# A change to a kernel

A Trainium2 kernel in raw Bass. Each change is traced through the code before it is run; then its result is given, and at the end why.

## The kernel

This version passes the check below. Parts that the changes do not touch are left out, as marked.

~~~python
from contextlib import ExitStack
import concourse.bass as bass
from concourse import mybir
F32 = mybir.dt.float32
F32R = mybir.dt.float32r
I32 = mybir.dt.int32
ALU = mybir.AluOpType
ACT = mybir.ActivationFunctionType
AXIS = mybir.AxisListType
HEADS = 8
PATCH = 16
HIDDEN = 512
TOP_K = 2
TICKS = 64
CHUNKS = 4
TILES = 4
# ... lines 17 to 23 left out
        self.before, self.first, self.each = before, first, each
# ... lines 25 to 55 left out
def build(nc, x, txt, tok_w, tok_b, cls_tok, pos_emb, w_qkv, b_qkv, w_proj, b_proj, gate_w, w13, w2, norm_w, out):
    B, C, IMG, _ = x.shape
    TXT, D = txt.shape[1:]
    GRID = IMG // PATCH
    IMG_T = GRID * GRID + 1
    S = IMG_T + TXT
    N = B * S
    E = gate_w.shape[0]
    CAP = -(-5 * TOP_K * N // (4 * E))
    D0, D1 = split(D)
# ... lines 66 to 69 left out
    SP = S + 1
    ROWS = S * HEADS
    W = HEADS * D
    ROW = D + 1 + E + 1
    TM = -(-CAP // (CHUNKS * TILES))
    TM += TM % 2
    SLOTS = CHUNKS * TILES * TM
    CN = TILES * TM
    HT = HIDDEN // 128
    ADDED = 16 * TILES * CHUNKS // 2
    KP = C * PATCH * PATCH
    KT = KP // 128
    SEQS = min(B, 16)
    RT = B // SEQS
    IR = SEQS * GRID
# ... lines 85 to 88 left out
    images_rows = nc.dram_tensor("images_rows", (B, IMG_T, D), F32, kind="Internal").ap()
# ... lines 90 to 92 left out
    with persistent:
        def sb(name, shape, dt=F32, at=None):
            return (at or persistent).enter_context(nc.sbuf_tensor(name, shape, dt))
        def sem(name):
            return persistent.enter_context(nc.semaphore(name))
        bank = [persistent.enter_context(nc.psum_tensor(f"bank{n}", [128, 512], F32)) for n in range(8)]
# ... lines 99 to 101 left out
        ident = sb("ident", [128, 128])
        earlier = sb("earlier", [T0, T0])
        ones = sb("ones", [T0, T0])
        expert_no = sb("expert_no", [T0, 2, E])
        slot_base = sb("slot_base", [T0, 2, E])
        dump_row = sb("dump_row", [T0, 2, TOP_K])
        real = sb("real", [T0, 2, 1])
# ... lines 109 to 132 stand in the diff
        def sa(name, shape, dt=F32):
            return sb(name, shape, dt, attention)
        wq_h = sa("wq_h", [128, 3 * W], F32R)
        wq_l = sa("wq_l", [128, 3 * W], F32R)
        wq_hl = sa("wq_hl", [128, 3 * W], F32R)
        wq_hb = sa("wq_hb", [128, 3 * W], F32R)
        wp_h = sa("wp_h", [128, HEADS, D], F32R)
        wp_l = sa("wp_l", [128, HEADS, D], F32R)
        wp_hl = sa("wp_hl", [128, HEADS, D], F32R)
        proj_bias = sa("proj_bias", [T0, D])
        gate_t = sa("gate_t", [128, 2, E])
# ... lines 144 to 163 stand in the diff
        q_l1 = sa("q_l1", [64, ROWS + 1], F32R)
# ... lines 165 to 171 left out
        v_l = sa("v_l", [T0, HEADS, 2, D], F32R)
        v_out = sa("v_out", [T0, 4, 2 * D])
        probs = sa("probs", [T0, 3, 2, SP])
        pt2_h = sa("pt2_h", [T0, 2, 2, SP], F32R)
        pt2_l = sa("pt2_l", [T0, 2, 2, SP], F32R)
        xt_h = sa("xt_h", [128, 2, SP], F32R)
        xt_l = sa("xt_l", [128, SP], F32R)
        xt_l1 = sa("xt_l1", [128, SP], F32R)
        h_in = sa("h_in", [T0, 2, D])
        h_res = sa("h_res", [T0, 2, D])
        x_norm = sa("x_norm", [T0, 2, D + D1])
        h_mid = sa("h_mid", [T0, 2, D])
        z_row = sa("z_row", [T0, 2, ROW])
# ... lines 185 to 198 left out
        base = sa("base", [T0, E])
# ... lines 200 to 203 left out
        experts = ExitStack()
        def se(name, shape, dt=F32):
            return sb(name, shape, dt, experts)
# ... lines 207 to 211 left out
        down_l = se("down_l", [128, HT, D], F32R)
        zs_in = se("zs_in", [TM, CHUNKS, TILES, ROW])
        zs = se("zs", [TM, 2, TILES, D + D1])
        zst_h = se("zst_h", [128, 2, 2, CN], F32R)
        zst_l = se("zst_l", [128, 2, 2, CN], F32R)
        silu = se("silu", [128, HT, CN])
        act = se("act", [128, 2, HT, CN])
# ... lines 219 to 224 stand in the diff
        h_loaded = sem("h_loaded")
# ... lines 226 to 263 left out
        ew_full = sem("ew_full")
# ... lines 265 to 270 stand in the diff
        zt_full = sem("zt_full")
# ... lines 272 to 280 left out
        y_added = [sem(f"y_added{n}") for n in range(2)]
        block = persistent.enter_context(nc.Block())
        def load_tokens(eng, dst, b, signal):
            eng.dma_start(dst[0:IMG_T, 0, :], images_rows[b]).then_inc(signal, 16)
# ... lines 285 to 304 left out
        def carried(eng, row, carrier):
            cell = 1
            def wait(signal, value):
                nonlocal cell
                eng.wait_ge(signal, value)
                if not isinstance(value, int):
                    at = TICKS * row + cell
                    carrier(tick[0:1, at:at + 1])
                    cell += 1
            return wait
        def step_counter(eng, signal, wait=None):
            class Steps:
# ... lines 317 to 319 left out
                def __call__(self, ins, carry=False):
                    self.n += 1
                    ins.then_inc(signal, 1)
                    (wait if wait and carry else eng.wait_ge)(signal, self.start + self.n)
            return Steps()
        @block.sync
        def _(sp):
            def load_w(dst, src, third, signal):
                if third == 2:
                    sp.dma_start(dst, src).then_inc(signal, 16)
                    return
                to = dst.rearrange("p (n c) -> p n c", c=2 * D)
                of = src.rearrange("p (n k d) -> p n k d", k=2, d=D)
# ... lines 333 to 338 stand in the diff
                sp.dma_start(gate_t[:, 0, :], gate_cols[0:128, :]).then_inc(const_loaded, 16)
                sp.dma_start(gate_t[0:D1, 1, :], gate_cols[128:D, :]).then_inc(const_loaded, 16)
                norm_c = norm_w.rearrange("e d -> d e")
# ... lines 342 to 390 stand in the diff
                return rows[t * T0:t * T0 + (T1 if t else T0), c * 2 * D:(c + 1) * 2 * D]
# ... lines 392 to 406 left out
            def turn(i, part):
# ... lines 408 to 414 left out
                if part != "last":
                    for loaded in v_loaded:
                        sp.wait_ge(loaded, i * 32 + 32)
# ... lines 418 to 423 left out
                if part != "last":
# ... lines 425 to 431 stand in the diff
            store_v(0, 0, "before", 1)
            double_q(0, "before")
            def load_expert(e):
                rows = w13[e].rearrange("(t p) d -> p t d", p=128)
                sp.dma_start(up_raw[:, :, 0:D], rows).then_inc(ew_loaded, 16)
                sp.dma_start(up_raw[:, :, D:], rows[:, :, 128:D]).then_inc(ew_loaded, 16)
                sp.dma_start(down_raw[:, 0, :], w2[e, 0:128, :]).then_inc(ew_loaded, 16)
                sp.dma_start(down_raw[0:D1, 1, :], w2[e, 128:D, :]).then_inc(ew_loaded, 16)
            def load_z(e, chunks):
                for c in chunks:
                    src = slot_rows[bass.ds(e * SLOTS + c * CN, CN), :].rearrange("(t p) d -> p t d", p=TM)
                    sp.dma_start(zs_in[:, c, :, :], src).then_inc(z_loaded[c], 16)
# ... lines 444 to 453 left out
            def turn3(e):
                sp.wait_ge(ew_full, e * 6 + 6)
                load_expert(e + 1)
                for c in range(CHUNKS):
                    sp.wait_ge(y_ready, e * CHUNKS + (c + 1))
                    sp.wait_ge(tokens_read, e * CHUNKS + (c + 1))
# ... lines 460 to 463 left out
            for added in y_added:
                sp.wait_ge(added, ADDED * E)
        @block.gpsimd
        def _(pool):
            wait = carried(pool, 0, lambda to: nc.gpsimd.tensor_tensor(to, tick[0:1, 0:1], tick[0:1, 0:1], ALU.add))
            step = step_counter(pool, pool_step, wait)
            nc.gpsimd.memset(ident[:], 0.0).then_inc(const_made, 1)
# ... lines 471 to 477 stand in the diff
            nc.gpsimd.affine_select(out=earlier[:], in_=earlier[:], compare_op=ALU.is_gt, fill=0.0, base=0,
                                    pattern=[[1, T0]], channel_multiplier=-1).then_inc(const_ready, 1)
            nc.gpsimd.affine_select(out=real[:], in_=real[:], compare_op=ALU.is_gt, fill=0.0, base=S,
                                    pattern=[[-T0, 2], [0, 1]], channel_multiplier=-1).then_inc(const_ready, 1)
            nc.gpsimd.memset(ones[:], 1.0).then_inc(const_ready, 1)
            nc.gpsimd.memset(minus_half[:], -0.5).then_inc(const_ready, 1)
            nc.gpsimd.iota(expert_no[:], pattern=[[0, 2], [1, E]], base=-E, channel_multiplier=0,
                           allow_small_or_imprecise_dtypes=True).then_inc(const_ready, 1)
            nc.gpsimd.iota(slot_base[:], pattern=[[0, 2], [SLOTS, E]], base=0, channel_multiplier=0,
# ... lines 487 to 511 stand in the diff
                step(nc.gpsimd.tensor_tensor(y, v, minus_half[0:T0, 0:2], ALU.pow))
            def rs_polish(which):
                v, y, t, u = (rs[:, which, k, :] for k in range(4))
                step(nc.gpsimd.tensor_tensor(t, y, y, ALU.mult))
                step(nc.gpsimd.tensor_tensor(t, t, v, ALU.mult), carry=True)
                step(nc.gpsimd.tensor_scalar(u, t, -0.5, 1.5, ALU.mult, ALU.add))
                return nc.gpsimd.tensor_tensor(y, y, u, ALU.mult)
            def v_low(b, n):
                wait(v_high, b * HALF + (n + 1))
                g = slice(2 * n, 2 * n + 2)
                nc.gpsimd.tensor_tensor(v_l[:, g], v_l[:, g].bitcast(F32), v_h[:, g].bitcast(F32), ALU.subtract).then_inc(v_ready, 1)
            def ln1_start(b):
                wait(ln1_stats, b + 1)
# ... lines 525 to 574 left out
            def turn(i, part, start):
# ... lines 576 to 592 left out
                wait(ln2_stats, i + 1)
# ... lines 594 to 597 left out
                        v_low(i + 1, n)
# ... lines 599 to 611 stand in the diff
            step(rs_polish(0))
            for t in range(2):
                ln1_apply(t)
            for n in range(2):
# ... lines 616 to 621 stand in the diff
            at = at + n0 + (LAST - 1) * n_mid
# ... lines 623 to 626 left out
            at += step.n
# ... lines 628 to 638 stand in the diff
                                        ALU.subtract).then_inc(act_low, 1)
            def add_rows(e, c, first):
                if c == 0 and not first:
                    for added in y_added:
                        wait(added, e * ADDED)
                wait(tokens_read, e * CHUNKS + (c + 1))
                wait(y_ready, e * CHUNKS + (c + 1))
                for t in range(TILES):
                    pool.indirect_dma_start(
                        out=out, out_offset=bass.IndirectOffsetOnAxis(ap=token_i[:, c, t:t + 1], axis=0),
# ... lines 649 to 655 stand in the diff
                        add_rows(e, c - 1, first)
                add_rows(e, CHUNKS - 1, first)
            turn3(0, True)
            with pool.Fori(1, E) as e:
                turn3(e, False)
# ... lines 661 to 686 stand in the diff
                a.wait_ge(ring_full, position(part, i, name))
                return ring_bank(part, name)
            def qk_high(i, part, kind, n):
# ... lines 690 to 696 left out
                nc.scalar.copy(r[0:64, 2 * n + 1, :], src[64:128, 2, 0:S]).then_inc(ring_act, 1)
            def xt_high(i, part, b):
                src = use(part, i, ("xt", 0))[:, 0:2 * S].rearrange("p (k s) -> p k s", k=2)
                nc.scalar.copy(xt_h[:, :, 0:S], src).then_inc(ring_act, 1)
# ... lines 701 to 724 left out
            def o_high(i, part, g):
                src = use(part, i, ("pv", g))
                cols = slice(S * g, S * (g + 1))
# ... lines 728 to 735 left out
            def turn(i, part):
# ... lines 737 to 761 left out
                    v_evac(i, part, i + 1, 4)
# ... lines 763 to 769 stand in the diff
            for kind in "qk":
# ... lines 771 to 778 left out
            def up_high(e, u):
                a.wait_ge(ew_full, e * 6 + (u + 1))
                nc.scalar.copy(up_w[:, 2 * u:2 * u + 2], bank[u][:].rearrange("p (r k d) -> p r k d", r=2, k=2)).then_inc(ew_high, 1)
# ... lines 782 to 837 left out
            with a.Fori(1, E - 1) as e:
                turn3(e, True)
            turn3(E - 1, False)
        @block.vector
        def _(v):
# ... lines 843 to 892 stand in the diff
                e = uses.who(name)
# ... lines 894 to 1017 left out
            def turn(i, part, start):
# ... lines 1019 to 1054 left out
                        qk_low(i, part, "k", n)
                route_logits(part, i, i)
# ... lines 1057 to 1063 stand in the diff
            step.turn(at)
# ... lines 1065 to 1098 left out
            v.wait_ge(rows_scattered, 64 * B)
            nc.vector.memset(minus_half[0:1, 2:3], -0.5).then_inc(stage2_done, 1)
            v.wait_ge(stage2_done, 4)
            def z_scale(e, c):
                v.wait_ge(z_loaded[c], e * 16 + 16)
                if not (isinstance(e, int) and e == 0 and c < 2):
                    v.wait_ge(zt_full, e * CHUNKS + (c - 1))
                for t in range(TILES):
                    s_ = zs_in[:, c, t, ROW - 1:ROW]
# ... lines 1108 to 1113 stand in the diff
                    last = nc.vector.scalar_tensor_tensor(zst_l[:, c % 2, k, :], bank[4 + k][:, 0:CN],
                                                          norm_cols[:, k, bass.ds(e, 1)], zst_h[:, c % 2, k, :].bitcast(F32),
                                                          ALU.mult, ALU.subtract)
                last.then_inc(zt_low, 1)
            def gated(e, c, h):
# ... lines 1119 to 1121 left out
                nc.vector.tensor_tensor(act[:, c % 2, h, :], silu[:, h, :], bank[n % 4][:, 0:CN], ALU.mult).then_inc(act_ready, 1)
            def y_rows(e, c, first):
                v.wait_ge(z_weighted, e * CHUNKS + (c + 1))
                if not (first and c < 2):
                    v.wait_ge(y_added[c % 2], e * ADDED + 16 * TILES * (c // 2))
# ... lines 1127 to 1164 left out
            with v.Fori(1, E - 1) as e:
                turn3(e, False, True)
            turn3(E - 1, False, False)
        @block.tensor
        def _(pe):
            def passes(dst, pairs):
# ... lines 1171 to 1203 stand in the diff
            pe.wait_ge(const_loaded, 16 * 6)
# ... lines 1205 to 1227 left out
            def x_side(t=None):
                cols = slice(0, SP) if t is None else slice(t * T0, t * T0 + (T1 if t else T0))
# ... lines 1230 to 1418 left out
            def down(e, c, first):
# ... lines 1420 to 1424 left out
                for t in range(TILES):
                    rows = slice(t * TM, (t + 1) * TM)
                    pairs = []
# ... lines 1428 to 1461 left out
            turn3(0, True, True)
# ... lines 1463 to 1469 stand in the diff
    capacity = -(-5 * TOP_K * tokens // (4 * experts))
    tile = -(-capacity // (CHUNKS * TILES))
    return CHUNKS * TILES * (tile + tile % 2)
def kernel(**inputs):
    import numpy as np
    import concourse.bacc as bacc
    from concourse.bass_utils import run_bass_kernel_spmd
    nc = bacc.Bacc("TRN2", target_bir_lowering=False, num_devices=1)
    arrays, args = {}, []
    for name in _INS:
        a = np.ascontiguousarray(inputs[name])
        arrays[f"in_{name}"] = a
        args.append(nc.dram_tensor(f"in_{name}", a.shape, mybir.dt.from_np(a.dtype), kind="ExternalInput").ap())
    batch, text, width = arrays["in_txt"].shape
    grid = arrays["in_x"].shape[2] // PATCH
    tokens = batch * (grid * grid + 1 + text)
    rows = tokens + slots_of(tokens, arrays["in_L0_ffn_gate_w"].shape[0])
    out = nc.dram_tensor("out_rows", (rows, width), F32, kind="ExternalOutput").ap()
    build(nc, *args, out)
    r = run_bass_kernel_spmd(nc, [arrays], core_ids=[0])
    return r.results[0]["out_rows"][:tokens].reshape(batch, -1, width)
~~~

## The check

Each version is built for the chip and then run in the instruction-level simulator with its race detector on. The run must end, and the outputs must be finite and agree with the reference within bounds. A version can fail by a data race, a semaphore race, a deadlock, NaN or inf, wrong values, a read of memory that it has not written, or a refusal by the build. The simulator fills memory that was never written with NaN and refuses most reads of bytes that still belong to an earlier tile. The race detector takes semaphore waits and drains, with what follows from them, as order. Queue order serves between TensorE's matmuls and transposes, except in the row-tile case below; on another engine it does not order a compute instruction's write after an earlier compute instruction's read, whatever the distance. It also counts as data races, when nothing orders them, two engines on one PSUM bank and 32-partition quadrant, reads included; two matmuls from different row tiles of one tiling mode into one bank and quadrant; and two Pool instructions in which different Q7 cores both read or both write the same 16 partitions, the cores being counted from each operand's start partition. A wait on an engine's compute instruction covers its earlier compute instructions. Most reads of SBUF or PSUM bytes last written under another tensor's name are refused, padding included.

## Change 1, to the kernel above

~~~diff
--- before.py
+++ after.py
@@ -109,24 +109,33 @@
         minus_half = sb("minus_half", [128, 4])
         tick = sb("tick", [1, 3 * TICKS])
         norm_cols = sb("norm_cols", [128, 2, E])
+        tile_first = sb("tile_first", [TM, CHUNKS, TILES])
+        empty_row = sb("empty_row", [TM, ROW])
         const_made = sem("const_made")
         const_ready = sem("const_ready")
         const_loaded = sem("const_loaded")
         slots_cleared = sem("slots_cleared")
-        w_loaded = sem("w_loaded")
+        w_loaded = [sem(f"w_loaded{n}") for n in range(4)]
         w_high = sem("w_high")
         w_low = sem("w_low")
+        w_rows_cleared = sem("w_rows_cleared")
         bias_loaded = sem("bias_loaded")
         bias_high = sem("bias_high")
+        bias_low = sem("bias_low")
+        bias_placed = sem("bias_placed")
+        tok_loaded = sem("tok_loaded")
         images_loaded = sem("images_loaded")
         image_args_loaded = sem("image_args_loaded")
         regrouped = sem("regrouped")
         token_bias = sem("token_bias")
+        tok_full = sem("tok_full")
+        tok_high = sem("tok_high")
+        tok_low = sem("tok_low")
         pt_full = sem("pt_full")
         pt_high = sem("pt_high")
         pt_low = sem("pt_low")
         emb_full = sem("emb_full")
-        emb_free = sem("emb_free")
+        emb_ready = sem("emb_ready")
         emb_stored = sem("emb_stored")
         stage1_done = sem("stage1_done")
         attention = ExitStack()
@@ -144,20 +153,22 @@
         stage1 = ExitStack()
         def s1(name, shape, dt=F32):
             return sb(name, shape, dt, stage1)
-        w_raw = s1("w_raw", [128, 2, W])
+        w_raw = [s1(f"w_raw{n}", [128, 2, W]) for n in range(2)]
         img = s1("img", [IR, C, PY])
         img_grouped = s1("img_grouped", [IR, GRID, KP])
         tok_raw = s1("tok_raw", [128, 2, KP])
         tok_h = s1("tok_h", [128, KT, D], F32R)
         tok_l = s1("tok_l", [128, KT, D], F32R)
-        pt_h = s1("pt_h", [128, KT, IR], F32R)
-        pt_l = s1("pt_l", [128, KT, IR], F32R)
+        pt_h = s1("pt_h", [128, 2, KT, IR], F32R)
+        pt_l = s1("pt_l", [128, 2, KT, IR], F32R)
         pos = s1("pos", [IR, GRID * D])
         tok_bias = s1("tok_bias", [IR, D])
         emb = s1("emb", [IR, GRID, D])
         cls = s1("cls", [B, D])
         cls_pos = s1("cls_pos", [B, D])
-        init_row = s1("init_row", [TM, CHUNKS * TILES, ROW])
+        bias_raw = s1("bias_raw", [W // 128, 2 * D])
+        bias_h = s1("bias_h", [W // 128, 2 * D], F32R)
+        bias_l = s1("bias_l", [W // 128, 2 * D], F32R)
         stage1.close()
         q_h = sa("q_h", [128, 2, ROWS + 1], F32R)
         q_l = sa("q_l", [128, ROWS + 1], F32R)
@@ -219,6 +230,7 @@
         act_h = se("act_h", [128, 2, HT, CN], F32R)
         act_l = se("act_l", [128, 2, HT, CN], F32R)
         y_out = se("y_out", [TM, 2, TILES, D])
+        token_f = se("token_f", [TM, CHUNKS, TILES])
         token_i = se("token_i", [TM, CHUNKS, TILES], I32)
         experts.close()
         pads_ready = sem("pads_ready")
@@ -265,6 +277,7 @@
         ew_high = sem("ew_high")
         ew_low = sem("ew_low")
         z_loaded = [sem(f"z_loaded{n}") for n in range(CHUNKS)]
+        empty_marked = sem("empty_marked")
         tokens_read = sem("tokens_read")
         z_scaled = sem("z_scaled")
         z_weighted = sem("z_weighted")
@@ -333,6 +346,55 @@
                 for k in range(2):
                     sp.dma_start(to[:, :, 128 * k:128 * k + 128], of[:, :, k, 0:128]).then_inc(signal, 16)
                     sp.dma_start(to[:, :, 256 + D1 * k:256 + D1 * k + D1], of[:, :, k, 128:D]).then_inc(signal, 16)
+            sp.dma_start(tok_raw[:, 0, :], tok_w[0:128, :]).then_inc(tok_loaded, 16)
+            sp.dma_start(tok_raw[0:D1, 1, :], tok_w[128:D, :]).then_inc(tok_loaded, 16)
+            def load_images(r):
+                src = x[r * SEQS:(r + 1) * SEQS].rearrange("b c (g y) w -> b g c (y w)", y=PATCH)
+                for s in range(SEQS):
+                    sp.dma_start(img[s * GRID:(s + 1) * GRID, :, :], src[s]).then_inc(images_loaded, 16)
+            def load_third(n):
+                raw = w_raw[n % 2]
+                cols = slice(n * W, (n + 1) * W)
+                load_w(raw[:, 0, :], w_qkv[0:128, cols], n, w_loaded[n])
+                for half in range(2):
+                    load_w(raw[half * D1:(half + 1) * D1, 1, :], w_qkv[128:D, cols], n, w_loaded[n])
+            def store_images(r):
+                sp.wait_ge(emb_ready, GRID * (r + 1))
+                for s in range(SEQS):
+                    dst = images_rows[r * SEQS + s, 1:IMG_T, :].rearrange("(h w) d -> h w d", w=GRID)
+                    sp.dma_start(dst, emb[s * GRID:(s + 1) * GRID, :, :]).then_inc(emb_stored, 16)
+            load_images(0)
+            load_third(0)
+            sp.dma_start(tok_bias[:], tok_b.rearrange("(a d) -> a d", a=1).to_broadcast([IR, D])).then_inc(image_args_loaded, 16)
+            pos_rows = pos_emb[0, 1:IMG_T, :].rearrange("(h w) d -> h (w d)", w=GRID)
+            for s in range(SEQS):
+                sp.dma_start(pos[s * GRID:(s + 1) * GRID, :], pos_rows).then_inc(image_args_loaded, 16)
+            sp.dma_start(cls[:], cls_tok[0].to_broadcast([B, D])).then_inc(image_args_loaded, 16)
+            sp.dma_start(cls_pos[:], pos_emb[0, 0:1, :].to_broadcast([B, D])).then_inc(image_args_loaded, 16)
+            load_third(1)
+            for r in range(1, RT):
+                sp.wait_ge(regrouped, GRID * r)
+                load_images(r)
+            for n in range(3):
+                rows = W // (2 * D)
+                load_w(bias_raw[n * rows:(n + 1) * rows, :], b_qkv[n * W:(n + 1) * W].rearrange("(n c) -> n c", c=2 * D), n, bias_loaded)
+            sp.wait_ge(w_low, 1)
+            load_third(2)
+            sp.wait_ge(token_bias, 2)
+            sp.dma_start(images_rows[:, 0, :], cls[:]).then_inc(emb_stored, 16)
+            for r in range(RT - 1):
+                store_images(r)
+            sp.wait_ge(w_low, 2)
+            wp = w_proj.rearrange("(h d) n -> d h n", d=D)
+            as_heads = w_raw[1][:].rearrange("p a (h n) -> p a h n", h=HEADS)
+            sp.dma_start(as_heads[:, 0], wp[0:128]).then_inc(w_loaded[3], 16)
+            for half in range(2):
+                sp.dma_start(as_heads[half * D1:(half + 1) * D1, 1], wp[128:D]).then_inc(w_loaded[3], 16)
+            sp.wait_ge(w_rows_cleared, 1)
+            sp.wait_ge(bias_high, 1)
+            sp.dma_start(wq_hb[64:65, :].bitcast(F32), bias_h[:].bitcast(F32)).then_inc(bias_placed, 16)
+            sp.wait_ge(bias_low, 1)
+            sp.dma_start(wq_hb[96:97, :].bitcast(F32), bias_l[:].bitcast(F32)).then_inc(bias_placed, 16)
             sp.dma_start(proj_bias[:], b_proj.rearrange("(a d) -> a d", a=1).to_broadcast([T0, D])).then_inc(const_loaded, 16)
             with nc.allow_non_contiguous_dma(reason="few small columns"):
                 gate_cols = gate_w.rearrange("e d -> d e")
@@ -342,49 +404,9 @@
                 sp.dma_start(norm_cols[:, 0, :], norm_c[0:128, :]).then_inc(const_loaded, 16)
                 sp.dma_start(norm_cols[0:D1, 1, :], norm_c[128:D, :]).then_inc(const_loaded, 16)
                 sp.dma_start(norm_cols[D1:2 * D1, 1, :], norm_c[128:D, :]).then_inc(const_loaded, 16)
-            sp.dma_start(tok_raw[:, 0, :], tok_w[0:128, :]).then_inc(image_args_loaded, 16)
-            sp.dma_start(tok_raw[0:D1, 1, :], tok_w[128:D, :]).then_inc(image_args_loaded, 16)
-            sp.dma_start(tok_bias[:], tok_b.rearrange("(a d) -> a d", a=1).to_broadcast([IR, D])).then_inc(image_args_loaded, 16)
-            pos_rows = pos_emb[0, 1:IMG_T, :].rearrange("(h w) d -> h (w d)", w=GRID)
-            for s in range(SEQS):
-                sp.dma_start(pos[s * GRID:(s + 1) * GRID, :], pos_rows).then_inc(image_args_loaded, 16)
-            sp.dma_start(cls[:], cls_tok[0].to_broadcast([B, D])).then_inc(image_args_loaded, 16)
-            sp.dma_start(cls_pos[:], pos_emb[0, 0:1, :].to_broadcast([B, D])).then_inc(image_args_loaded, 16)
-            for r in range(RT):
-                if r:
-                    sp.wait_ge(regrouped, r)
-                for s in range(SEQS):
-                    src = x[r * SEQS + s].rearrange("c (g y) w -> g c (y w)", y=PATCH)
-                    sp.dma_start(img[s * GRID:(s + 1) * GRID, :, :], src).then_inc(images_loaded, 16)
-            for n in range(3):
-                if n:
-                    sp.wait_ge(w_low, n)
-                cols = slice(n * W, (n + 1) * W)
-                load_w(w_raw[:, 0, :], w_qkv[0:128, cols], n, w_loaded)
-                for half in range(2):
-                    load_w(w_raw[half * D1:(half + 1) * D1, 1, :], w_qkv[128:D, cols], n, w_loaded)
-            sp.wait_ge(w_low, 3)
-            wp = w_proj.rearrange("(h d) n -> d h n", d=D)
-            as_heads = w_raw[:].rearrange("p a (h n) -> p a h n", h=HEADS)
-            sp.dma_start(as_heads[:, 0], wp[0:128]).then_inc(w_loaded, 16)
-            for half in range(2):
-                sp.dma_start(as_heads[half * D1:(half + 1) * D1, 1], wp[128:D]).then_inc(w_loaded, 16)
-            sp.wait_ge(w_low, 4)
-            for row in (64, 96):
-                for n in range(2):
-                    load_w(w_raw[row:row + 1, n, :], b_qkv[n * W:(n + 1) * W].rearrange("(a d) -> a d", a=1), n, bias_loaded)
-            sp.wait_ge(bias_high, 2)
-            for row in (64, 96):
-                sp.dma_start(w_raw[row:row + 1, 0, :], b_qkv[2 * W:3 * W].rearrange("(a d) -> a d", a=1)).then_inc(bias_loaded, 16)
-            for r in range(RT):
-                sp.wait_ge(emb_free, GRID * (r + 1))
-                for s in range(SEQS):
-                    dst = images_rows[r * SEQS + s, 1:IMG_T, :].rearrange("(h w) d -> h w d", w=GRID)
-                    sp.dma_start(dst, emb[s * GRID:(s + 1) * GRID, :, :]).then_inc(emb_stored, 16)
-            sp.wait_ge(token_bias, 2)
-            sp.dma_start(images_rows[:, 0, :], cls[:]).then_inc(emb_stored, 16)
+            store_images(RT - 1)
             sp.wait_ge(emb_stored, 16 * (B + 1))
-            sp.wait_ge(slots_cleared, 16 * (E + 1))
+            sp.wait_ge(bias_placed, 32)
             def v_chunk(n):
                 t, c = n // 4, n % 4
                 rows = v_rows.rearrange("(s h) d -> s (h d)", h=HEADS)
@@ -425,7 +447,7 @@
                     double_q(i, part)
                     store_v(i + 1, i, part, 1)
             sp.wait_ge(stage1_done, 4)
-            sp.wait_ge(pads_ready, 1)
+            sp.wait_ge(pads_ready, 2)
             load_tokens(sp, h_in, 0, h_loaded)
             store_v(0, 0, "before", 0)
             load_v(0, 0)
@@ -471,7 +493,7 @@
             nc.gpsimd.memset(earlier[:], 1.0).then_inc(const_made, 1)
             nc.gpsimd.memset(real[:], 1.0).then_inc(const_made, 1)
             nc.gpsimd.memset(tick[:], 0.0).then_inc(const_made, 1)
-            nc.gpsimd.memset(init_row[:], 0.0).then_inc(const_made, 1)
+            nc.gpsimd.memset(empty_row[:], 0.0).then_inc(const_made, 1)
             pool.wait_ge(const_made, 5)
             nc.gpsimd.affine_select(out=ident[:], in_=ident[:], compare_op=ALU.not_equal, fill=1.0, base=0,
                                     pattern=[[-1, 128]], channel_multiplier=1).then_inc(const_ready, 1)
@@ -487,25 +509,20 @@
                            allow_small_or_imprecise_dtypes=True).then_inc(const_ready, 1)
             nc.gpsimd.iota(dump_row[:], pattern=[[2 * T0, 2], [T0, TOP_K]], base=E * SLOTS, channel_multiplier=1,
                            allow_small_or_imprecise_dtypes=True).then_inc(const_ready, 1)
-            nc.gpsimd.iota(init_row[:, :, D:D + 1], pattern=[[TM, CHUNKS * TILES], [0, 1]], base=N, channel_multiplier=1,
+            nc.gpsimd.iota(tile_first[:], pattern=[[TILES * TM, CHUNKS], [TM, TILES]], base=0, channel_multiplier=0,
                            allow_small_or_imprecise_dtypes=True).then_inc(const_ready, 1)
-            pool.wait_ge(const_ready, 9)
+            nc.gpsimd.iota(empty_row[:, D:D + 1], pattern=[[0, 1]], base=N, channel_multiplier=1,
+                           allow_small_or_imprecise_dtypes=True).then_inc(const_ready, 1)
+            pool.wait_ge(const_ready, 10)
+            pool.wait_ge(emb_stored, 16 * (B + 1))
+            pool.wait_ge(bias_placed, 32)
+            pool.engine_nop().then_inc(stage1_done, 1)
+            pool.wait_ge(stage1_done, 4)
             for e in range(E):
                 dst = slot_rows[e * SLOTS:(e + 1) * SLOTS, :].rearrange("(t p) d -> p t d", p=TM)
-                pool.dma_start(dst, init_row[:]).then_inc(slots_cleared, 16)
-            pool.dma_start(out[N:N + SLOTS, :].rearrange("(t p) d -> p t d", p=TM), init_row[:, :, 0:D]).then_inc(slots_cleared, 16)
-            for r in range(RT):
-                pool.wait_ge(images_loaded, 16 * SEQS * (r + 1))
-                if r:
-                    pool.wait_ge(pt_full, KT + 2 * GRID * r)
-                for gw in range(GRID):
-                    src = img[:].rearrange("p c (y g x) -> p (c y) g x", g=GRID, x=PATCH)[:, :, gw, :]
-                    last = nc.gpsimd.tensor_copy(img_grouped[:, gw, :].rearrange("p (r x) -> p r x", x=PATCH), src)
-                last.then_inc(regrouped, 1)
-            pool.wait_ge(emb_stored, 16 * (B + 1))
-            pool.wait_ge(slots_cleared, 16 * (E + 1))
-            pool.engine_nop().then_inc(stage1_done, 1)
-            pool.wait_ge(stage1_done, 4)
+                pool.dma_start(dst, empty_row[:].unsqueeze(1).to_broadcast([TM, CHUNKS * TILES, ROW])).then_inc(slots_cleared, 16)
+            pool.dma_start(out[N:N + SLOTS, :].rearrange("(t p) d -> p t d", p=TM),
+                           empty_row[:, 0:D].unsqueeze(1).to_broadcast([TM, CHUNKS * TILES, D])).then_inc(slots_cleared, 16)
             def rs_start(which):
                 v, y, t, u = (rs[:, which, k, :] for k in range(4))
                 step(nc.gpsimd.tensor_scalar(v, mean_var[:, which, :, 1], LN_EPS, None, ALU.add))
@@ -599,13 +616,13 @@
                 rms_scale(i)
                 return step.n
             pads = [q_h[:, :, ROWS:], q_l[:, ROWS:], q_l1[:, ROWS:], k_h[:, ROWS:], k_l[:, ROWS:], k_hl[:, ROWS:],
-                    v_l[:], probs[:], xt_h[:], xt_l[:], xt_l1[0:64, :], h_in[:], h_res[:], base[:], z_row[:]]
+                    xt_h[:], xt_l[:], xt_l1[0:64, :], h_in[:], h_res[:], base[:], z_row[:]]
             for p in pads:
                 step(nc.gpsimd.memset(p.bitcast(F32) if p.dtype == F32R else p, 0.0))
             step(nc.gpsimd.memset(xt_l1[64:128, :].bitcast(F32), 1.0))
             nc.gpsimd.iota(z_row[:, :, D:D + 1], pattern=[[T0, 2], [0, 1]], base=-S, channel_multiplier=1,
                            allow_small_or_imprecise_dtypes=True).then_inc(pads_ready, 1)
-            wait(pads_ready, 1)
+            wait(pads_ready, 2)
             at = step.n
             step.turn(at)
             ln1_start(0)
@@ -616,6 +633,7 @@
                 v_low(0, n)
             at += step.n
             n0 = turn(0, "first", at)
+            pool.wait_ge(slots_cleared, 16 * (E + 1))
             n_mid = n0 + 11
             with pool.Fori(1, LAST) as i:
                 assert turn(i, "mid", (i - 1) * n_mid + (at + n0)) == n_mid, step.n - n0
@@ -628,11 +646,6 @@
             wait(rows_scattered, 64 * B)
             pool.engine_nop().then_inc(stage2_done, 1)
             wait(stage2_done, 4)
-            def token_numbers(e, c, first):
-                wait(z_loaded[c], e * 16 + 16)
-                if not first:
-                    wait(y_added[c % 2], e * ADDED - (64 if c < 2 else 0))
-                nc.gpsimd.tensor_copy(token_i[:, c, :], zs_in[:, c, :, D]).then_inc(tokens_read, 1)
             def act_lows(e, c, h):
                 pool.wait_ge(act_high, e * CHUNKS * HT + (c * HT + h + 1))
                 nc.gpsimd.tensor_tensor(act_l[:, c % 2, h, :], act[:, c % 2, h, :], act_h[:, c % 2, h, :].bitcast(F32),
@@ -649,7 +662,6 @@
                         in_=y_out[:, c % 2, t, :], in_offset=None, compute_op=ALU.add).then_inc(y_added[c % 2], 16)
             def turn3(e, first):
                 for c in range(CHUNKS):
-                    token_numbers(e, c, first)
                     for h in range(HT):
                         act_lows(e, c, h)
                     if c:
@@ -661,26 +673,42 @@
         @block.scalar
         def _(a):
             wait = carried(a, 1, lambda to: nc.scalar.copy(to, tick[0:1, 0:1]))
-            for n in range(3):
-                a.wait_ge(w_loaded, 16 * (12, 24, 27)[n])
+            def regroup(r, gw):
+                src = img[:].rearrange("p c (y g x) -> p (c y) g x", g=GRID, x=PATCH)[:, :, gw, :]
+                nc.scalar.copy(img_grouped[:, gw, :].rearrange("p (r x) -> p r x", x=PATCH), src).then_inc(regrouped, 1)
+            def third_high(n):
+                a.wait_ge(w_loaded[n], 16 * (12, 12, 3)[n])
                 cols = slice(n * W, (n + 1) * W)
-                nc.scalar.copy(wq_h[:, cols], w_raw[:, 0, :]).then_inc(w_high, 1)
-                nc.scalar.copy(wq_hl[:, cols], w_raw[:, 1, :]).then_inc(w_high, 1)
-            a.wait_ge(w_loaded, 16 * 30)
-            as_heads = w_raw[:].rearrange("p a (h n) -> p a h n", h=HEADS)
-            nc.scalar.copy(wp_h[:], as_heads[:, 0]).then_inc(w_high, 1)
-            nc.scalar.copy(wp_hl[:], as_heads[:, 1]).then_inc(w_high, 1)
-            for k in range(KT):
-                a.wait_ge(pt_full, k + 1)
-                nc.scalar.copy(tok_h[:, k, :], bank[k % 2][:, 0:D]).then_inc(pt_high, 1)
-            for g in range(RT * GRID):
+                nc.scalar.copy(wq_h[:, cols], w_raw[n % 2][:, 0, :])
+                nc.scalar.copy(wq_hb[0:D1, cols], w_raw[n % 2][0:D1, 1, :])
+                nc.scalar.copy(wq_hl[:, cols], w_raw[n % 2][:, 1, :]).then_inc(w_high, 1)
+            def patches_high(g):
                 for half in range(2):
                     n = 2 * g + half
-                    a.wait_ge(pt_full, KT + n + 1)
-                    src = bank[2 + n % 2][:, 0:3 * IR].rearrange("p (k r) -> p k r", k=3)
-                    nc.scalar.copy(pt_h[:, 3 * half:3 * half + 3, :], src).then_inc(pt_high, 1)
+                    a.wait_ge(pt_full, n + 1)
+                    src = bank[n % 4][:, 0:3 * IR].rearrange("p (k r) -> p k r", k=3)
+                    nc.scalar.copy(pt_h[:, g % 2, 3 * half:3 * half + 3, :], src).then_inc(pt_high, 1)
+            a.wait_ge(images_loaded, 16 * SEQS)
+            for gw in range(GRID):
+                regroup(0, gw)
+            for k in range(KT):
+                a.wait_ge(tok_full, k + 1)
+                nc.scalar.copy(tok_h[:, k, :], bank[4 + k % 2][:, 0:D]).then_inc(tok_high, 1)
+            for r in range(RT):
+                third_high(r)
+                for gw in range(GRID):
+                    patches_high(r * GRID + gw)
+                if r == 0:
+                    a.wait_ge(bias_loaded, 16 * 9)
+                    nc.scalar.copy(bias_h[:], bias_raw[:]).then_inc(bias_high, 1)
+            for n in range(RT, 3):
+                third_high(n)
+            a.wait_ge(w_loaded[3], 16 * 3)
+            as_heads = w_raw[1][:].rearrange("p a (h n) -> p a h n", h=HEADS)
+            nc.scalar.copy(wp_h[:], as_heads[:, 0])
+            nc.scalar.copy(wp_hl[:], as_heads[:, 1]).then_inc(w_high, 1)
             a.wait_ge(emb_stored, 16 * (B + 1))
-            a.wait_ge(bias_high, 3)
+            a.wait_ge(bias_placed, 32)
             nc.scalar.copy(minus_half[0:1, 3:4], minus_half[0:1, 3:4]).then_inc(stage1_done, 1)
             a.wait_ge(stage1_done, 4)
             def use(part, i, name):
@@ -763,7 +791,7 @@
                 route_exps(i)
                 for n in range(5, 8) if nxt else []:
                     v_evac(i, part, i + 1, n)
-            a.wait_ge(pads_ready, 1)
+            a.wait_ge(pads_ready, 2)
             xt_high(0, "before", 0)
             for n in range(8):
                 v_evac(0, "before", 0, n)
@@ -843,50 +871,63 @@
             wait = carried(v, 2, lambda to: nc.vector.tensor_copy(to, tick[0:1, 0:1]))
             step = step_counter(v, dve_step)
             alone = [step_counter(v, signal, wait) for signal in stats_step]
-            for n in range(3):
-                v.wait_ge(w_high, 2 * (n + 1))
+            def regroup(r, gw):
+                v.wait_ge(pt_full, 2 * ((r - 1) * GRID + gw + 1))
+                src = img[:].rearrange("p c (y g x) -> p (c y) g x", g=GRID, x=PATCH)[:, :, gw, :]
+                nc.vector.tensor_copy(img_grouped[:, gw, :].rearrange("p (r x) -> p r x", x=PATCH), src).then_inc(regrouped, 1)
+            def third_low(n):
+                v.wait_ge(w_high, n + 1)
                 cols = slice(n * W, (n + 1) * W)
-                nc.vector.tensor_copy(wq_hb[0:D1, cols], wq_hl[0:D1, cols].bitcast(F32))
-                nc.vector.memset(wq_hb[64:128, cols].bitcast(F32), 0.0)
-                nc.vector.tensor_tensor(wq_l[:, cols], w_raw[:, 0, :], wq_h[:, cols].bitcast(F32), ALU.subtract)
-                step(nc.vector.tensor_tensor(wq_hl[64:128, cols], w_raw[64:128, 1, :],
-                                             wq_hl[64:128, cols].bitcast(F32), ALU.subtract))
-                nc.vector.memset(tok_l[:, 0, 0:1].bitcast(F32), 0.0).then_inc(w_low, 1)
-            v.wait_ge(w_high, 8)
-            as_heads = w_raw[:].rearrange("p a (h n) -> p a h n", h=HEADS)
-            nc.vector.tensor_tensor(wp_l[:], as_heads[:, 0], wp_h[:].bitcast(F32), ALU.subtract)
-            step(nc.vector.tensor_tensor(wp_hl[64:128], as_heads[64:128, 1], wp_hl[64:128].bitcast(F32), ALU.subtract))
-            nc.vector.memset(tok_l[:, 0, 0:1].bitcast(F32), 0.0).then_inc(w_low, 1)
-            for n in range(3):
-                v.wait_ge(bias_loaded, 16 * (16 if n < 2 else 18))
-                cols = slice(n * W, (n + 1) * W)
-                src = w_raw[:, n % 2, :]
-                nc.vector.tensor_copy(wq_hb[64:65, cols], src[64:65, :])
-                step(nc.vector.tensor_copy(wq_hb[96:97, cols], src[96:97, :]))
-                nc.vector.tensor_tensor(wq_hb[96:97, cols], src[96:97, :], wq_hb[96:97, cols].bitcast(F32),
-                                        ALU.subtract).then_inc(bias_high, 1)
-            v.wait_ge(bias_high, 3)
-            v.wait_ge(image_args_loaded, 16 * (5 + SEQS))
+                raw = w_raw[n % 2]
+                nc.vector.tensor_tensor(wq_l[:, cols], raw[:, 0, :], wq_h[:, cols].bitcast(F32), ALU.subtract)
+                nc.vector.tensor_tensor(wq_hl[64:128, cols], raw[64:128, 1, :], wq_hl[64:128, cols].bitcast(F32),
+                                        ALU.subtract).then_inc(w_low, 1)
+            def patches_low(g):
+                for half in range(2):
+                    n = 2 * g + half
+                    v.wait_ge(pt_high, n + 1)
+                    src = bank[n % 4][:, 0:3 * IR].rearrange("p (k r) -> p k r", k=3)
+                    ks = slice(3 * half, 3 * half + 3)
+                    nc.vector.tensor_tensor(pt_l[:, g % 2, ks, :], src, pt_h[:, g % 2, ks, :].bitcast(F32), ALU.subtract).then_inc(pt_low, 1)
+            def embedded(g):
+                r, gw = g // GRID, g % GRID
+                if gw == 0 and r:
+                    v.wait_ge(emb_stored, 16 * (SEQS * r + 1))
+                v.wait_ge(emb_full, g + 1)
+                nc.vector.tensor_tensor(emb[:, gw, :], bank[6 + g % 2][0:IR, 0:D], pos_g[:, gw, :], ALU.add).then_inc(emb_ready, 1)
+            nc.vector.memset(wq_hb[64:128, :].bitcast(F32), 0.0).then_inc(w_rows_cleared, 1)
+            for k in range(KT):
+                v.wait_ge(tok_high, k + 1)
+                nc.vector.tensor_tensor(tok_l[:, k, :], bank[4 + k % 2][:, 0:D], tok_h[:, k, :].bitcast(F32), ALU.subtract).then_inc(tok_low, 1)
+            v.wait_ge(image_args_loaded, 16 * (3 + SEQS))
             pos_g = pos[:].rearrange("p (w d) -> p w d", w=GRID)
             nc.vector.tensor_tensor(pos_g, pos_g, tok_bias[:].unsqueeze(1).to_broadcast([IR, GRID, D]), ALU.add).then_inc(token_bias, 1)
             nc.vector.tensor_tensor(cls[:], cls[:], cls_pos[:], ALU.add).then_inc(token_bias, 1)
-            for k in range(KT):
-                v.wait_ge(pt_high, k + 1)
-                nc.vector.tensor_tensor(tok_l[:, k, :], bank[k % 2][:, 0:D], tok_h[:, k, :].bitcast(F32), ALU.subtract).then_inc(pt_low, 1)
             v.wait_ge(token_bias, 2)
-            for g in range(RT * GRID):
-                r, gw = g // GRID, g % GRID
-                for half in range(2):
-                    n = 2 * g + half
-                    v.wait_ge(pt_high, KT + n + 1)
-                    src = bank[2 + n % 2][:, 0:3 * IR].rearrange("p (k r) -> p k r", k=3)
-                    ks = slice(3 * half, 3 * half + 3)
-                    nc.vector.tensor_tensor(pt_l[:, ks, :], src, pt_h[:, ks, :].bitcast(F32), ALU.subtract).then_inc(pt_low, 1)
-                if gw == 0 and r:
-                    v.wait_ge(emb_stored, 16 * SEQS * r)
-                v.wait_ge(emb_full, g + 1)
-                nc.vector.tensor_tensor(emb[:, gw, :], bank[4][0:IR, 0:D], pos_g[:, gw, :], ALU.add).then_inc(emb_free, 1)
+            for r in range(RT):
+                third_low(r)
+                for gw in range(GRID):
+                    g = r * GRID + gw
+                    patches_low(g)
+                    if gw:
+                        embedded(g - 1)
+                if r + 1 < RT:
+                    v.wait_ge(images_loaded, 16 * SEQS * (r + 2))
+                    for gw in range(GRID):
+                        regroup(r + 1, gw)
+                embedded(r * GRID + GRID - 1)
+                if r == 0:
+                    v.wait_ge(bias_high, 1)
+                    nc.vector.tensor_tensor(bias_l[:], bias_raw[:], bias_h[:].bitcast(F32), ALU.subtract).then_inc(bias_low, 1)
+            for n in range(RT, 3):
+                third_low(n)
+            v.wait_ge(w_high, 4)
+            as_heads = w_raw[1][:].rearrange("p a (h n) -> p a h n", h=HEADS)
+            nc.vector.tensor_tensor(wp_l[:], as_heads[:, 0], wp_h[:].bitcast(F32), ALU.subtract)
+            nc.vector.tensor_tensor(wp_hl[64:128], as_heads[64:128, 1], wp_hl[64:128].bitcast(F32), ALU.subtract).then_inc(w_low, 1)
+            v.wait_ge(w_low, 4)
             v.wait_ge(emb_stored, 16 * (B + 1))
+            v.wait_ge(bias_placed, 32)
             nc.vector.memset(minus_half[0:1, 2:3], -0.5).then_inc(stage1_done, 1)
             v.wait_ge(stage1_done, 4)
             def use(part, i, name):
@@ -1057,7 +1098,9 @@
                 choose_likelihood(i)
                 choose_expert(0)
                 return step.n
-            v.wait_ge(pads_ready, 1)
+            step(nc.vector.memset(probs[:], 0.0))
+            nc.vector.memset(v_l[:].bitcast(F32), 0.0).then_inc(pads_ready, 1)
+            v.wait_ge(pads_ready, 2)
             nc.vector.memset(logits[:], 0.0)
             step(nc.vector.memset(h_mid[:], 0.0))
             at = step.n
@@ -1108,6 +1151,12 @@
                     nc.vector.tensor_scalar(zs[:, c % 2, t, 0:D], zs_in[:, c, t, 0:D], s_, None, ALU.mult)
                     last = nc.vector.tensor_scalar(zs[:, c % 2, t, D:], zs_in[:, c, t, 128:D], s_, None, ALU.mult)
                 last.then_inc(z_scaled, 1)
+                if not (isinstance(e, int) and e == 0):
+                    v.wait_ge(y_added[c % 2], e * ADDED - (64 if c < 2 else 0))
+                number = zs_in[:, c, :, D]
+                nc.vector.scalar_tensor_tensor(token_f[:, c, :], number, float(N), tile_first[:, c, :], ALU.is_ge, ALU.mult).then_inc(empty_marked, 1)
+                v.wait_ge(empty_marked, e * CHUNKS + (c + 1))
+                nc.vector.tensor_tensor(token_i[:, c, :], token_f[:, c, :], number, ALU.add).then_inc(tokens_read, 1)
             def zt_l(e, c):
                 v.wait_ge(zt_high, e * CHUNKS + (c + 1))
                 for k in range(2):
@@ -1171,33 +1220,42 @@
                 for n, (lhs, rhs) in enumerate(pairs):
                     last = nc.tensor.matmul(dst, lhs, rhs, start=(n == 0), stop=(n == len(pairs) - 1))
                 return last
-            pe.wait_ge(const_ready, 9)
-            pe.wait_ge(image_args_loaded, 16 * (5 + SEQS))
+            def turn_patches(g):
+                r, gw = g // GRID, g % GRID
+                pe.wait_ge(regrouped, g + 1)
+                for half in range(2):
+                    n = 2 * g + half
+                    if n >= 4:
+                        pe.wait_ge(pt_low, n - 3)
+                    for k in range(3):
+                        kk = 3 * half + k
+                        last = nc.tensor.transpose(bank[n % 4][:, k * IR:(k + 1) * IR],
+                                                   img_grouped[:, gw, 128 * kk:128 * kk + 128], ident[0:IR, 0:IR])
+                    last.then_inc(pt_full, 1)
+            def embed(g):
+                if g >= 2:
+                    pe.wait_ge(emb_ready, g - 1)
+                pe.wait_ge(pt_low, 2 * g + 2)
+                pairs = []
+                for k in range(KT):
+                    ph, pl = pt_h[:, g % 2, k, :], pt_l[:, g % 2, k, :]
+                    pairs += [(ph, tok_h[:, k, :]), (ph, tok_l[:, k, :]), (pl, tok_h[:, k, :])]
+                passes(bank[6 + g % 2][0:IR, 0:D], pairs).then_inc(emb_full, 1)
+            pe.wait_ge(const_ready, 10)
+            pe.wait_ge(tok_loaded, 32)
             for k in range(KT):
                 if k >= 2:
-                    pe.wait_ge(pt_low, k - 1)
-                nc.tensor.transpose(bank[k % 2][:, 0:128], tok_raw[:, 0, 128 * k:128 * k + 128], ident[:])
-                nc.tensor.transpose(bank[k % 2][:, 128:D], tok_raw[0:D1, 1, 128 * k:128 * k + 128], ident[0:D1, 0:D1]).then_inc(pt_full, 1)
+                    pe.wait_ge(tok_low, k - 1)
+                nc.tensor.transpose(bank[4 + k % 2][:, 0:128], tok_raw[:, 0, 128 * k:128 * k + 128], ident[:])
+                nc.tensor.transpose(bank[4 + k % 2][:, 128:D], tok_raw[0:D1, 1, 128 * k:128 * k + 128], ident[0:D1, 0:D1]).then_inc(tok_full, 1)
+            turn_patches(0)
+            pe.wait_ge(tok_low, KT)
             for g in range(RT * GRID):
-                r, gw = g // GRID, g % GRID
-                if gw == 0:
-                    pe.wait_ge(regrouped, r + 1)
-                for half in range(2):
-                    n = 2 * g + half
-                    if n >= 2:
-                        pe.wait_ge(pt_low, KT + n - 1)
-                    for k in range(3):
-                        kk = 3 * half + k
-                        last = nc.tensor.transpose(bank[2 + n % 2][:, k * IR:(k + 1) * IR],
-                                                   img_grouped[:, gw, 128 * kk:128 * kk + 128], ident[0:IR, 0:IR])
-                    last.then_inc(pt_full, 1)
-                if g:
-                    pe.wait_ge(emb_free, g)
-                pe.wait_ge(pt_low, KT + 2 * g + 2)
-                pairs = []
-                for k in range(KT):
-                    pairs += [(pt_h[:, k, :], tok_h[:, k, :]), (pt_h[:, k, :], tok_l[:, k, :]), (pt_l[:, k, :], tok_h[:, k, :])]
-                passes(bank[4][0:IR, 0:D], pairs).then_inc(emb_full, 1)
+                if g + 1 < RT * GRID and (g + 1) % GRID:
+                    turn_patches(g + 1)
+                embed(g)
+                if g + 1 < RT * GRID and (g + 1) % GRID == 0:
+                    turn_patches(g + 1)
             pe.wait_ge(emb_stored, 16 * (B + 1))
             nc.tensor.transpose(bank[0][0:1, 0:1], ident[0:1, 0:1], ident[0:1, 0:1]).then_inc(stage1_done, 1)
             pe.wait_ge(stage1_done, 4)
@@ -1463,7 +1521,6 @@
             with pe.Fori(1, E - 1) as e:
                 turn3(e, False, True)
             turn3(E - 1, False, False)
-    return SLOTS
 _INS = ["x", "txt", "L0_tok_W", "L0_tok_b", "L0_tok_cls_tok", "L0_tok_pos_emb", "L0_attn_W_qkv", "L0_attn_b_qkv",
         "L0_attn_W_proj", "L0_attn_b_proj", "L0_ffn_gate_w", "L0_ffn_w13", "L0_ffn_w2", "L0_ffn_norm_w"]
 def slots_of(tokens, experts):
~~~

### Trace

Step 1, the hunks in order.
- Persistent: `tile_first`, `empty_row` are new. `w_loaded` becomes four semaphores, and `w_rows_cleared`, `bias_low`, `bias_placed`, `tok_*`, `emb_ready` appear.
- Stage 1 SBUF: a second `w_raw`, `pt_h`/`pt_l` doubled, `bias_raw`/`bias_h`/`bias_l` new, `init_row` gone.
- Experts: `token_f`, `empty_marked`.
- SP: loads reordered, bias rows placed by SBUF-to-SBUF DMA, stores split by `r`; `pads_ready` becomes 2.
- Pool: two iotas, clears by broadcast after the stage barrier, no regrouping, no `token_numbers`, fewer pads, later wait on `slots_cleared`.
- ACT and DVE: regrouping, splitting of thirds, patches over `bank[n % 4]`, tokens over banks 4 and 5, embeddings over 6 and 7.
- DVE: `probs` and `v_l` clears, token numbers in `z_scale`.
- PE: `turn_patches` runs ahead of `embed`.
- `return SLOTS` is dropped; `kernel` does not use it.

Step 2, sizes. `wq_hl[64:128]` beside `half * D1` gives D1 = 64, D = 192, W = 1536. Two halves of three k-tiles give KT = 6, KP = 768, C = 3. `ident[0:IR, 0:IR]` bounds IR at 128. Halves are needed only where 6*IR > 512, so IR is at least 86 and, with SEQS at most 16, GRID is at least 6. `min(B, 16)` with RT above 1 fits GRID = 8, IR = 128, IMG = 128 best. B is probably 32, so RT = 2. The shapes themselves are not printed; this remains an inference.

Step 3, embedding pipeline. Is any bank reused early? For n = 4 PE waits `pt_low` 1, so DVE has finished n = 0. For n = 16 it waits 13. `embed(2)` waits `emb_ready` 1 before bank 6 is written again. `embed(15)` waits 14. ACT rewrites `pt_h[:, 0]` for g = 2 after `pt_full` 5, signalled by a transpose queued behind `embed(0)`; matmuls complete in program order. Token k = 2 waits `tok_low` 1. The banks hold.

Step 4, regrouping. ACT adds 8 to `regrouped`; SP waits for 8, then loads images 1. DVE waits `images_loaded` 512 and, at gw = 0, `pt_full` 2; at gw = 7, 16. Could PE block first? At g = 7 it runs `embed(7)`, needing `emb_ready` 6 and `pt_low` 16. DVE gives both before the regrouping. `turn_patches(8)` then needs `regrouped` 9, which DVE gives before `embedded(7)`. No cycle there. `embedded(8)` waits `emb_stored` 16*17 = 272: the class-token DMA plus 16 stores. The second set of stores waits for `emb_ready` 16, so nothing else can meet 272.

Step 5, weights. `w_loaded[0]` and `[1]` receive 3*4 DMAs, `[2]` and `[3]` receive 3, matching `(12, 12, 3)` and `16 * 3`. Is `w_raw[0]` overwritten early by third 2? SP waits `w_low` 1. DVE signalled it after `w_high` 1, so ACT's three reads are covered. The projection goes into `w_raw[1]` after `w_low` 2. ACT writes `wq_hb[0:D1]` while DVE clears rows 64 to 127; these are disjoint.

Step 6, biases. Loads: 4+4+1 = 9, as waited. Rows are 1536/384 = 4 per third, 12 in all, which is W // 128. SP waits for the clear, `bias_high` and `bias_low`. The DMA pairs a [1, 4608] destination with a [12, 384] source. Element counts agree at 4608, and dim 0 alone carries the partitions on both sides. Whether the builder wants equal shapes is not settled by the printed lines; the Trainium skill does not say.

Step 7, clears and numbers. `const_ready` has eight earlier increments and two iotas, which makes 10. `empty_row` holds N+p; `tile_first` adds (4c+t)*TM when the number is at least N, giving the old N+p+tile*TM. `token_f` is waited for through `empty_marked`. Before `token_i` is written again, c = 0 of expert 1 needs `y_added[0]` 64, and c = 2 needs 128: exactly the adds that read those numbers. `z_scale` on DVE can wait for these, as Pool's adds depend on the preceding expert's work. The clears now finish behind `turn(0, "first", at)`. Whether that turn already scatters lies in left-out lines.

Step 8, pads. Pool adds one and DVE adds one, and every printed waiter asks for 2. `probs` has a `step` of its own before the increment; `v_l` carries the increment itself.

Step 9, space. Can both `w_raw` buffers fit? Bytes per partition; a tensor with fewer partitions still takes the bytes on all 128.
Attention before `stage1`: four wq at 18432 = 73728; three wp at 6144 = 18432; `proj_bias` 768; `gate_t` 64 for E = 8. Sum 92992.
Stage 1 with GRID = 8: `w_raw` 24576, `img` 3*2048*4 = 24576, `img_grouped` 24576, `tok_raw` 6144, `tok_h` and `tok_l` 9216, `pt_h` and `pt_l` 12288, `pos` 6144, `tok_bias` 768, `emb` 6144, `cls` and `cls_pos` 1536, bias three 4608. Sum 120576.
Together that is 213568. Persistent adds at least `ident` 512, `tick` 768, `empty_row` about 808, and `earlier` and `ones` at 260 or more each: roughly 216200.
The Trainium skill, on the SBUF page, gives 224 KiB active less 16 KiB descriptor scratch, about 208 KiB usable. The total is over by about 3 KB, even before unseen persistent tensors.
Before the change the same sum loses 12288+6144+4608 and gains about 12928 for `init_row`: near 205500, which fits. So the removal of `init_row` does not pay for the additions.
With GRID = 7 stage 1 would shrink by 9216 and fit, so the finding hangs on GRID = 8.

Step 10, weighing. Semaphore counts, bank reuse and the new token numbers close. The space overrun would come first, at allocation, and is certain if the images are 8 by 8 patches. The unequal DMA shapes lean the same way. Should the shapes be smaller or the scratch not reserved, a pass is likely. The forecast is a build refusal for lack of SBUF.

Verdict before the run: the build refuses it (chance of passing: 46 in 100).

### Result

The version passed the check.

## Why change 1 passed

A near version failed with a data race:

~~~text
RaceCondition: Single-core race (core 0)
WRITE(w_raw0) without proper synchronization with prior op READ(w_raw0) which is Activation instruction #15, but this WRITE is only synchronized with Activation instructions through #14. The current op is SDMA packets on HWDGE queue of SP (qSPDynamicHW) engines 0,1,2,3,4,5,6,7,8,9,10,11,12,13,14,15 (#87 on engine 0).
Prior Instruction I-1355 : ACT TensorCopy out=[dt.float32r@wq_hb_set:[[4608, 64], [1, 1536]]] in=[dt.float32@w_raw0_set+1536:[[3072, 64], [1, 1536]]] 
[cut]
~~~

From that version to this one (the hunks that bear on the fault; 16 others are left out):

~~~diff
--- before.py
+++ after.py
@@ -675,10 +678,9 @@
                 nc.scalar.copy(img_grouped[:, gw, :].rearrange("p (r x) -> p r x", x=PATCH), src).then_inc(regrouped, 1)
             def third_high(n):
-                for loaded in w_loaded[n:n + 1]:
-                    a.wait_ge(loaded, 16 * (12, 12, 3)[n])
+                a.wait_ge(w_loaded[n], 16 * (12, 12, 3)[n])
                 cols = slice(n * W, (n + 1) * W)
                 nc.scalar.copy(wq_h[:, cols], w_raw[n % 2][:, 0, :])
+                nc.scalar.copy(wq_hb[0:D1, cols], w_raw[n % 2][0:D1, 1, :])
                 nc.scalar.copy(wq_hl[:, cols], w_raw[n % 2][:, 1, :]).then_inc(w_high, 1)
-                nc.scalar.copy(wq_hb[0:D1, cols], w_raw[n % 2][0:D1, 1, :])
             def patches_high(g):
                 for half in range(2):
~~~

The easiest place to break is the reuse of `w_raw[0]`. `third_high(0)` reads it in three ACT copies, and SP later overwrites it with `load_third(2)`. SP waits only for `w_low` 1. DVE gives that after `v.wait_ge(w_high, n + 1)`, so the chain covers ACT only up to the instruction carrying `w_high`.

In this version that increment sits on the last copy: `nc.scalar.copy(wq_hl[:, cols], w_raw[n % 2][:, 1, :]).then_inc(w_high, 1)`, after the `wq_hb[0:D1, cols]` copy. By the check's stated rule, a wait on an engine's compute instruction covers its earlier compute instructions.

The near version issued the `wq_hb` copy after the increment. Its message names that pair: I-1355, a TensorCopy from `w_raw0` into `wq_hb` on 64 partitions, Activation #15, while the SP DMA write was ordered only through #14. The write is likely from `load_third(2)`, the printed reload of that buffer. Moving one copy ahead of the signal closes the race. `w_raw[1]` has the same shape: its reload for the projection waits for `w_low` 2, which follows `w_high` 2. The deciding rule comes from the check's text and the message.

On a chip. No chip run of this version is shown, and a pass in the simulator leaves that open.

The trace in hindsight. The forecast was wrong. Step 9 used GRID = 8 for the space total, and step 10 let that decide the forecast, but it came from step 2, which reasoned that halves are needed only "where 6*IR > 512" and then took GRID = 8 as the best fit. Nothing prints that: two halves of three k-tiles are also legal for a smaller IR, so neither "at least 86" nor GRID = 8 follows. Its sums are right for GRID = 8, yet the trace itself found that GRID = 7 takes 9216 bytes off and fits, and that the other sizes are unprinted. The pass shows that the real allocation fits. A total resting on a guessed shape should have stayed open.

Step 10 also let the unequal shapes of the bias DMA lean towards refusal. Both sides hold 4608 elements and the build accepted them. Steps 3 and 4 used g = 15 and `embedded(8)` from the same guess; the pairing of waits they describe does not depend on it.

Step 5 was right and visited the deciding place: it noted that `w_high` covers ACT's three reads.

To carry over. When a staging buffer is reloaded behind a chain of semaphores, check that the reader's increment sits on its last read of that buffer or on a later compute instruction of the same engine. Do not forecast a space refusal from a dimension that the printed code does not fix.
